# A change to a kernel

A Trainium2 kernel in raw Bass. Each change is traced through the code before it is run; then its result is given, and at the end why.

## The inputs

The reference program's inputs, by name, type and shape:

~~~text
L0_attn_inputs: float32 [4, 1024, 256]
L0_attn_attn_mask: bool [256, 256]
L0_attn_Wq: float32 [256, 256]
L0_attn_bq: float32 [256]
L0_attn_Wk: float32 [256, 256]
L0_attn_bk: float32 [256]
L0_attn_Wv: float32 [256, 256]
L0_attn_bv: float32 [256]
L0_attn_Wo: float32 [256, 256]
L0_attn_bo: float32 [256]
L0_attn_ln1_g: float32 [256]
L0_attn_ln1_b: float32 [256]
L0_attn_W1: float32 [256, 1024]
L0_attn_b1: float32 [1024]
L0_attn_W2: float32 [1024, 256]
L0_attn_b2: float32 [256]
L0_attn_ln2_g: float32 [256]
L0_attn_ln2_b: float32 [256]
L0_ffn_router_w: float32 [8, 256]
L0_ffn_expert_fc: float32 [8, 256, 1024]
L0_ffn_expert_proj: float32 [8, 256, 1024]
~~~

## The kernel

This version passes the check below. Parts that the changes do not touch are left out, as marked.

~~~python
from contextlib import ExitStack
import concourse.bass as bass
from concourse import mybir
ALU = mybir.AluOpType
ACT = mybir.ActivationFunctionType
F32 = mybir.dt.float32
I32 = mybir.dt.int32
AX_X = mybir.AxisListType.X
P = 128
B, L, D = 4, 1024, 256
TOK = B * L
H, DH = 16, 16
F = 1024
E, HD = 8, 1024
EPS_FLOW, EPS_LN = 1e-6, 1e-5
KT = D // P
T = 512
NC = T // P
G = TOK // T
GPB = L // T
NT = TOK // P
FT = F // P
HPT = P // DH
ROW = D + 4
SLOTS = NT + E - 1
FE = HD // P
UNDER_FFN = 3
NO_TOKEN = 1 << 20
class Event:
    def __init__(self, sem, per):
        self.sem, self.per = sem, per
    def wait(self, eng, g, k):
        value = g * self.per + k
        if not isinstance(value, int) or value > 0:
            eng.wait_ge(self.sem, value)
EVENTS = {
    "proj": 6, "sig": 4, "v": 2, "scan1": 4, "carry1": 1, "dot1": 2, "hs1": 1, "rden": 1, "cz": 1,
    "czt": 1, "cztc": 1, "bc1": 4, "scaled": 4, "scan2": 4, "carry2": 1, "dot2": 2, "hs2": 1, "cons": 1,
    "clip": 1, "exps": 2, "cum": 1, "csum": 1, "carry3": 1, "csr": 1, "comp0": 1, "comp": 1, "al0": 1,
    "al1": 1, "s3": 1, "s3t": 1, "s3tc": 1, "vp": NC, "bc3": 2, "qp": 2,
    "qm0": NC, "qm1": NC, "kt": NC, "ktc": NC, "s": 4 * NC, "sm": 4 * NC, "av": NC, "upd": NC, "sttmp": NC,
    "st": NC, "xatc": NC, "wo": NC, "xb": 1, "r1": NC, "bs1": NC, "ba1": NC, "ve1": NC, "rs1": NC, "n1": NC,
    "hg": NC, "h1": NC, "h1b": NC,
    "h1t": 2, "h1tc": 2, "w1": FT, "gelu": FT, "w2": FT, "r2": NC, "bs2": NC, "ba2": NC, "ve2": NC, "rs2": NC,
    "n2": NC, "lg2": NC, "l2": NC, "r3": NC, "bs3": NC, "ba3": NC, "ve3": NC, "rs3": NC, "xn": NC, "xr": NC,
    "xrt": NC, "xrtc": NC, "lgm": NC, "lg": NC,
}
SCHEDULE = [
    ("a_proj", 0), ("b_turn", 0), ("b_ffn", 0), ("a_dots1", 0), ("b_ffn", 1), ("a_share1", 0), ("b_ffn", 2),
    ("b_ffn", 3), ("a_dots2", 0), ("b_ffn", 4), ("a_comp", 0), ("a_share2", 0), ("b_ffn", 5), ("a_pairs", 0),
# ... lines 51 to 54 left out
]
def all_groups(eng, steps):
    def beside(ga, half, gb):
        for name, i in SCHEDULE:
            if name in steps:
                if name[0] == "a" and ga is not None:
                    steps[name](ga, half, i)
                if name[0] == "b" and gb is not None:
                    steps[name](gb, 1 - half, i)
    beside(0, 0, None)
    beside(1, 1, 0)
    with eng.Fori(1, G // 2) as i:
        beside(i * 2, 0, i * 2 - 1)
        beside(i * 2 + 1, 1, i * 2)
    beside(None, 0, G - 1)
def build(nc, x_d, xT_d, wqkvo_d, bq_d, bk_d, bv_d, bo_d, g1_d, be1_d, w1_d, b1_d, w2_d, b2_d, g2_d, be2_d,
          rw_d, fc_d, pj_d, out_d):
    ctx = ExitStack()
    with ctx:
        def sb(name, shape, dt=F32, stack=ctx):
            return stack.enter_context(nc.sbuf_tensor(name, shape, dt))
        def sem(name):
            return ctx.enter_context(nc.semaphore(name))
        ident = sb("ident", [P, P])
        upto = sb("upto", [P, P])
        before = sb("before", [P, P])
# ... lines 81 to 87 left out
        def s1(name, shape, dt=F32):
            return sb(name, shape, dt, part1)
# ... lines 90 to 99 left out
        r2, n2, lg2, l2, r3, xn = (s1(n, [P, 2, D]) for n in ("r2", "n2", "lg2", "l2", "r3", "xn"))
# ... lines 101 to 103 left out
        xrT = s1("xrT", [P, KT, P])
# ... lines 105 to 108 left out
        head_of = s1("head_of", [P, HPT])
# ... lines 110 to 116 left out
        kT = s1("kT", [P, KT, T])
        cc = s1("cc", [P, 2, KT, T])
        carry1, carry2 = s1("carry1", [P, 2 * KT]), s1("carry2", [P, 2 * KT])
        carry3 = s1("carry3", [P, H])
        rden = s1("rden", [P, 2, NC, H])
        cz, cz2 = s1("cz", [P, 2, NC, H]), s1("cz2", [P, 2, NC, H])
        czT, s3T = s1("czT", [P, P]), s1("s3T", [P, P])
        cons = s1("cons", [P, 2, NC, H])
        ex = s1("ex", [P, 2, NC, H])
        csum, csr, comp0 = (s1(n, [P, NC, H]) for n in ("csum", "csr", "comp0"))
        al0, al1 = s1("al0", [P, NC, H]), s1("al1", [P, NC, H])
        v = s1("v", [P, NC, D])
        vpad = s1("vpad", [P, NC, H // 2, 6 * DH])
        qm = s1("qm", [P, KT, HPT, P])
        sm = s1("sm", [P, 4, 4, P])
        ktok = s1("ktok", [P, 2, D])
        state, sttmp = s1("state", [P, KT, P]), s1("sttmp", [P, KT, P])
        xat = s1("xat", [P, 2, KT, P])
        xb = s1("xb", [P, NC, D])
        r1, n1, hg = s1("r1", [P, 2, D]), s1("n1", [P, 2, D]), s1("hg", [P, 2, D])
        part1.close()
        part2 = ExitStack()
        def s2(name, shape, dt=F32):
            return sb(name, shape, dt, part2)
# ... lines 141 to 152 left out
        place = s2("place", [P, NT, E])
        place_own, slot_f = s2("place_own", [P, NT, E]), s2("slot_f", [P, NT])
        slot = s2("slot", [P, NT], I32)
        passed, expert_f = s2("passed", [P, SLOTS, E]), s2("expert_f", [P, SLOTS])
        expert = s2("expert", [P, SLOTS], I32)
        we = s2("we", [P, E, 2, KT * HD])
        part2.close()
        bank = [ctx.enter_context(nc.psum_tensor(f"bank{n}", [P, 512], F32)) for n in range(8)]
        pa, ps0, ps1, pm, pc, pb, po0, po1 = bank
        SUMS, TURN, UPTO, TOTAL, ROUTE = 0, 128, 256, 320, 352
        BANK4 = [pa, ps0, ps1, pm]
        xs_d = nc.dram_tensor("routed_rows", [SLOTS * P, ROW], F32, kind="Internal").ap()
        ev = {name: Event(sem(name), per) for name, per in EVENTS.items()}
        S = {name: ev[name].sem for name in ev}
        weights_in, tables_in = sem("weights_in"), sem("tables_in")
        xT_in, x_in = [sem("xT_in0"), sem("xT_in1")], [sem("x_in0"), sem("x_in1")]
        masks, masks_done = sem("masks"), sem("masks_done")
        vector_ready = sem("vector_ready")
        apart_sem = sem("waits_apart")
        cleared = sem("cleared")
        experts_in = [sem(f"expert{e}_in") for e in range(E)]
# ... lines 174 to 178 left out
        M = {name: Event(sem("m_" + name), per) for name, per in {
            "turned": 1, "xsT": 1, "up": 2, "relu0": 1, "relu1": 1, "hturned": 2, "act": 2, "down": 1,
            "res": 1, "stats": 1, "aggr": 1, "vare": 1, "rstd": 1, "y": 1}.items()}
        block = ctx.enter_context(nc.Block())
        def apart(eng):
            eng.sem_inc(apart_sem, 1)
        def chunk(c):
            return slice(c * P, (c + 1) * P)
        def row(g, c):
            if isinstance(g, int):
                return xr[:, g * NC + c, 0:D]
            return xr[:, bass.ds(g * NC + c, 1), 0:D].rearrange("p a d -> p (a d)")
        def diag(c):
            return vpad[:, c].rearrange("p j (e k) -> p j e k", e=2)[:, :, :, 0:DH]
        fc = we[:, :, 0, :].rearrange("p e (k n) -> p e k n", k=KT)
        pj = we[:, :, 1, :].rearrange("p e (k n) -> p e k n", k=FE)
        def spread_q(eng, m, g, c):
            ev["qp"].wait(eng, g, m + 1)
            ev["s"].wait(eng, g, 4 * c - 2 + 2 * m)
            eng.tensor_tensor(qm[:, m], cc[:, 0, m, chunk(c)].unsqueeze(1).broadcast_to([P, HPT, P]),
                              head_of[:].unsqueeze(2).broadcast_to([P, HPT, P]), ALU.mult)\
                .then_inc(S[f"qm{m}"], 1)
        @block.sync
        def _(sp):
            sp.dma_start(wqkvo[:], wqkvo_d.rearrange("w (k p) n -> p w k n", p=P)).then_inc(weights_in, 16)
            for tile, src in ((bq, bq_d), (bk, bk_d), (b1, b1_d)):
                sp.dma_start(tile[:], src).then_inc(weights_in, 16)
            def load_xT(g, half):
                if not isinstance(g, int):
                    ev["proj"].wait(sp, g - 2, 6)
                sp.dma_start(xT[:, half], xT_d[:, :, g * T:g * T + T] if isinstance(g, int) else
                             xT_d[:, :, bass.ds(g * T, T)]).then_inc(xT_in[half], 16)
            def load_x(g, half):
                if not isinstance(g, int):
                    ev["r3"].wait(sp, g - 2, NC)
                src = x_d[:, g * NC:g * NC + NC] if isinstance(g, int) else x_d[:, bass.ds(g * NC, NC)]
                sp.dma_start(x[:, half], src).then_inc(x_in[half], 16)
# ... lines 216 to 227 left out
            for a in range(3):
                n = SLOTS // 3
                sp.dma_start(xs_d.rearrange("(s p) r -> p s r", p=P)[:, a * n:a * n + n, :],
                             empty[:].unsqueeze(1).broadcast_to([P, n, ROW])).then_inc(gone, 16)
            with sp.Fori(1, G // 2) as i:
                for half in range(2):
                    load_xT(i * 2 + half, half)
                    load_x(i * 2 + half, half)
            def load_expert(e):
                sp.dma_start(fc[:, e], fc_d[e].rearrange("(k p) n -> p k n", p=P)).then_inc(experts_in[e], 16)
                sp.dma_start(pj[:, e], pj_d[e].rearrange("(k p) n -> p k n", p=P)).then_inc(experts_in[e], 16)
# ... lines 239 to 246 left out
            def load_rows(t, s):
                j = t * 3 + s
                if not isinstance(t, int):
                    M["res"].wait(sp, j - 3, 1)
                    apart(sp)
                    sp.wait_ge(y_out[s], t * 16)
                    apart(sp)
                src = xs_d[j * P:j * P + P, :] if isinstance(j, int) else xs_d[bass.ds(j * P, P), :]
                sp.dma_start(xs[:, s], src).then_inc(xs_in[s], 16)
# ... lines 256 to 263 left out
        def _(pe):
# ... lines 265 to 290 left out
            def dots(g, ready, done):
                ev[ready].wait(pe, g, 2)
                for w in range(2):
                    for c in range(NC):
                        for m in range(KT):
                            at = SUMS + (w * NC + c) * H + m * HPT
                            last = nc.tensor.matmul(pc[:, at:at + HPT], cc[:, w, m, chunk(c)], head_of[:],
                                                    start=True, stop=True)
                last.then_inc(S[done], 1)
            def dots1(g, half, _):
                dots(g, "dot1", "hs1")
                ev["cz"].wait(pe, g, 1)
                nc.tensor.transpose(pc[:, TURN:TURN + P], cz[:].rearrange("p w c h -> p (w c h)"), ident[:])\
                    .then_inc(S["czt"], 1)
            def share1(g, half, _):
                ev["cztc"].wait(pe, g, 1)
                for n in range(4):
                    w, m = n // 2, n % 2
                    if n < 2:
                        ev["v"].wait(pe, g, n + 1)
                    else:
                        ev["sig"].wait(pe, g, n + 1)
                    for c in range(NC):
                        last = nc.tensor.matmul(BANK4[n][:, chunk(c)], share[:, w * NC + c, m, :], czT[:],
                                                start=True, stop=True)
                    last.then_inc(S["bc1"], 1)
            def dots2(g, half, _):
                dots(g, "dot2", "hs2")
# ... lines 319 to 333 left out
            def share2(g, half, _):
                ev["s3tc"].wait(pe, g, 1)
                for m in range(KT):
                    ev["scaled"].wait(pe, g, m + 1)
                    for c in range(NC):
                        last = nc.tensor.matmul(BANK4[m][:, chunk(c)], share[:, c, m, :], s3T[:],
                                                start=True, stop=True)
                    last.then_inc(S["bc3"], 1)
            def pairs(g, half, c):
                if c == 0:
                    ev["scaled"].wait(pe, g, 4)
                else:
                    ev["xatc"].wait(pe, g, c)
                for m in range(KT):
                    last = nc.tensor.transpose(pm[:, chunk(m)], kT[:, m, chunk(c)], ident[:])
                last.then_inc(S["kt"], 1)
                for m in range(KT):
                    ev[f"qm{m}"].wait(pe, g, c + 1)
                    for i, dst in enumerate((ps0, ps1)):
                        if c == 0 and m == 0 and i == 0:
                            ev["qp"].wait(pe, g, 2)
                        elif m == 0 and i == 0:
                            ev["sttmp"].wait(pe, g, c)
                        else:
                            ev["sm"].wait(pe, g, 4 * c + 2 * m + i - 1)
                        nc.tensor.matmul(dst[:], kT[:, m, chunk(c)],
                                         qm[:, m, 4 * i:4 * i + 4, :].rearrange("p h t -> p (h t)"),
                                         start=True, stop=True).then_inc(S["s"], 1)
            def mix(g, half, c):
                fresh = half == 0 and c == 0
                ev["ktc"].wait(pe, g, c + 1)
                if not fresh:
                    ev["st"].wait(pe, g, c)
                    for m in range(KT):
                        nc.tensor.matmul(pm[:, chunk(m)], state[:, m, :], cc[:, 0, m, chunk(c)],
                                         start=(m == 0), stop=False, skip_group_check=True)
                ev["vp"].wait(pe, g, c + 1)
                for m in range(KT):
                    for j in range(HPT // 2):
                        if j % 2 == 0:
                            ev["sm"].wait(pe, g, 4 * c + 2 * m + j // 2 + 1)
                        for e in range(2):
                            last = nc.tensor.matmul(
                                pm[32 * j:32 * j + 32, chunk(m)], vpad[:, c, 4 * m + j, 32 * e:32 * e + 32],
                                sm[:, 2 * m + j // 2, 2 * (j % 2) + e, :],
                                start=(fresh and m == 0 and e == 0), stop=False, skip_group_check=True)
                last.then_inc(S["av"], 1)
                for m in range(KT):
                    last = nc.tensor.matmul(ps0[:, chunk(m)], ktok[:, c % 2, chunk(m)],
                                            diag(c)[:, 4 * m:4 * m + 4], start=True, stop=True,
                                            skip_group_check=True)
                last.then_inc(S["upd"], 1)
                ev["xatc"].wait(pe, g, c + 1)
                if c == 0:
                    ev["qp"].wait(pe, g, 1)
                else:
                    ev["r1"].wait(pe, g, c)
                for m in range(KT):
                    last = nc.tensor.matmul(pa[:, 0:D], xat[:, c % 2, m, :], wo[:, m, :],
                                            start=(m == 0), stop=(m == KT - 1))
                last.then_inc(S["wo"], 1)
            def turn(g, half, _):
                ev["h1"].wait(pe, g, NC)
                for m in range(KT):
                    if m == 0:
                        ev["xrtc"].wait(pe, g - 1, NC)
                    else:
                        ev["h1tc"].wait(pe, g, 1)
                    for c in range(NC):
                        last = nc.tensor.transpose(pb[:, chunk(c)], h1[:, half, c, chunk(m)], ident[:])
                    last.then_inc(S["h1t"], 1)
            def ffn(g, half, f):
                if f < FT:
                    if f == 0:
                        ev["h1tc"].wait(pe, g, 2)
                    else:
                        ev["gelu"].wait(pe, g, f)
                    for k in range(KT):
                        last = nc.tensor.matmul(pb[:], w1[:, k, chunk(f)], h1T[:, k, :], start=(k == 0),
                                                stop=(k == KT - 1))
                    last.then_inc(S["w1"], 1)
                if f > 0:
                    ev["gelu"].wait(pe, g, f)
                    if f == 1:
                        ev["r2"].wait(pe, g - 1, NC)
                    for c in range(NC):
                        last = nc.tensor.matmul((po0, po1)[c // 2][:, (c % 2) * D:(c % 2) * D + D],
                                                hT[:, (f - 1) % 2, chunk(c)], w2[:, f - 1, :],
                                                start=(f == 1 and c % 2 == 0), stop=(f == FT),
                                                skip_group_check=True)
                    last.then_inc(S["w2"], 1)
            def route(g, half, c):
                ev["xn"].wait(pe, g, c + 1)
                if c == 0:
                    ev["gelu"].wait(pe, g, FT)
                ev["xrtc"].wait(pe, g, c)
                for m in range(KT):
                    last = nc.tensor.transpose(pb[:, chunk(m)], xn[:, c % 2, chunk(m)], ident[:])
                last.then_inc(S["xrt"], 1)
            def logit(g, half, c):
                ev["xrtc"].wait(pe, g, c + 1)
                ev["lg"].wait(pe, g, c)
                for m in range(KT):
                    last = nc.tensor.matmul(pc[:, ROUTE:ROUTE + E], xrT[:, m, :],
                                            rw[:, m, :], start=(m == 0), stop=(m == KT - 1))
                last.then_inc(S["lgm"], 1)
            pe.wait_ge(tables_in, 16 * 10)
            all_groups(pe, {"a_proj": project, "a_dots1": dots1, "a_share1": share1, "a_dots2": dots2,
                            "a_comp": comp, "a_share2": share2, "a_pairs": pairs, "a_mix": mix,
                            "b_turn": turn, "b_ffn": ffn, "b_route": route, "b_logit": logit})
            pe.wait_ge(rt, R_ONEHOT)
            flat = onehot[:].rearrange("p t e -> p (t e)")
            nc.tensor.matmul(pa[:, 0:NT * E], before[:], flat, start=True, stop=True)
            nc.tensor.matmul(ps0[:, 0:NT * E], ones[:], flat, start=True, stop=True).then_inc(sums_up, 1)
            h_bank, ht_bank, x_bank, o_bank = (ps0, ps1), (pm, pc), pa, pb
            def turn_rows(t, s):
                j = t * 3 + s
                pe.wait_ge(xs_in[s], t * 16 + 16)
                M["xsT"].wait(pe, j - 1, 1)
                for m in range(KT):
                    last = nc.tensor.transpose(x_bank[:, chunk(m)], xs[:, s, chunk(m)], ident[:])
                last.then_inc(M["turned"].sem, 1)
            def expert_of(j):
                at = expert[0:1, j:j + 1] if isinstance(j, int) else expert[0:1, bass.ds(j, 1)]
                return pe.value_load(at, min_val=0, max_val=E - 1)
            def up(j, e):
                M["xsT"].wait(pe, j, 1)
                for n in range(2):
                    M[f"relu{n}"].wait(pe, j - 1, 1)
                    for k in range(KT):
                        last = nc.tensor.matmul(h_bank[n][:], xsT[:, k, :], fc[:, bass.ds(e, 1), k, n * 512:n * 512 + 512].rearrange("p a n -> p (a n)"),
                                                start=(k == 0), stop=(k == KT - 1))
                    last.then_inc(M["up"].sem, 1)
            def down(j, e):
                M["act"].wait(pe, j, 2)
                M["res"].wait(pe, j - 1, 1)
                for f in range(FE):
                    last = nc.tensor.matmul(o_bank[:, 0:D], actT[:, f, :], pj[:, bass.ds(e, 1), f, :].rearrange("p a n -> p (a n)"),
                                            start=(f == 0), stop=(f == FE - 1))
                last.then_inc(M["down"].sem, 1)
            def turn_hidden(j):
                for n in range(2):
                    M[f"relu{n}"].wait(pe, j, 1)
                    M["act"].wait(pe, j - 1, n + 1)
                    for f in range(4):
                        last = nc.tensor.transpose(ht_bank[n][:, chunk(f)], relu[:, chunk(4 * n + f)], ident[:])
                    last.then_inc(M["hturned"].sem, 1)
# ... lines 481 to 502 left out
        def _(act):
            act.wait_ge(weights_in, 16 * 4)
            act.wait_ge(tables_in, 16 * 10)
            def squash(g, half, _):
                for n in range(4):
                    ev["proj"].wait(act, g, n + 1)
                    dst, bias, m = (qT, bq, n) if n < 2 else (kT, bk, n - 2)
                    nc.scalar.activation(dst[:, m, :], BANK4[n][:], ACT.Sigmoid, bias=bias[:, m:m + 1])\
                        .then_inc(S["sig"], 1)
            def take_share1(g, half, _):
                ev["czt"].wait(act, g, 1)
                nc.scalar.activation(czT[:], pc[:, TURN:TURN + P], ACT.Copy).then_inc(S["cztc"], 1)
            def exps(g, half, _):
                ev["cons"].wait(act, g, 1)
                ev["clip"].wait(act, g, 1)
                nc.scalar.activation(ex[:, 0], cons[:, 0], ACT.Exp, scale=-1.0).then_inc(S["exps"], 1)
                nc.scalar.activation(ex[:, 1], cons[:, 1], ACT.Exp).then_inc(S["exps"], 1)
            def take_share2(g, half, _):
                ev["s3t"].wait(act, g, 1)
                nc.scalar.activation(s3T[:], pc[:, TURN:TURN + P], ACT.Copy).then_inc(S["s3tc"], 1)
            def take_k(g, half, c):
                ev["kt"].wait(act, g, c + 1)
                ev["upd"].wait(act, g, c - 1)
                nc.scalar.activation(ktok[:, c % 2, :], pm[:, 0:D], ACT.Copy).then_inc(S["ktc"], 1)
            def take_x(g, half, c):
                ev["av"].wait(act, g, c + 1)
                ev["wo"].wait(act, g, c - 1)
                nc.scalar.activation(two_flat(xat, c % 2), pm[:, 0:D], ACT.Copy).then_inc(S["xatc"], 1)
            def two_flat(tile, n):
                return tile[:, n].rearrange("p a b -> p (a b)")
            def take_h(g, half, _):
                for m in range(KT):
                    ev["h1t"].wait(act, g, m + 1)
                    nc.scalar.activation(h1T[:, m, :], pb[:], ACT.Copy).then_inc(S["h1tc"], 1)
            def gelu(g, half, f):
                if f == FT:
                    return
                ev["w1"].wait(act, g, f + 1)
                ev["w2"].wait(act, g, f - 1)
                nc.scalar.activation(hT[:, f % 2, :], pb[:], ACT.Gelu, bias=b1[:, f:f + 1])\
                    .then_inc(S["gelu"], 1)
            def take_row(g, half, c):
                ev["xn"].wait(act, g, c + 1)
                nc.scalar.activation(row(g, c), xn[:, c % 2], ACT.Copy).then_inc(S["xr"], 1)
                ev["xrt"].wait(act, g, c + 1)
                ev["lgm"].wait(act, g, c)
                nc.scalar.activation(xrT[:].rearrange("p a b -> p (a b)"), pb[:, 0:D], ACT.Copy)\
                    .then_inc(S["xrtc"], 1)
            all_groups(act, {"a_proj": squash, "a_dots1": take_share1, "a_dots2": exps, "a_comp": take_share2,
                             "a_pairs": take_k, "a_mix": take_x, "b_turn": take_h, "b_ffn": gelu,
                             "b_route": take_row})
            def take_rows(j):
                M["turned"].wait(act, j, 1)
                M["up"].wait(act, j - 1, 2)
                nc.scalar.activation(xsT[:].rearrange("p a b -> p (a b)"), pa[:, 0:D], ACT.Copy)\
                    .then_inc(M["xsT"].sem, 1)
            def hidden(j, last):
                M["up"].wait(act, j, 2)
                M["hturned"].wait(act, j - 1, 2)
                nc.scalar.activation(relu[:, 512:1024], ps1[:], ACT.Relu).then_inc(M["relu1"].sem, 1)
                if not last:
                    take_rows(j + 1)
                M["down"].wait(act, j - 1, 1)
                for n, src in enumerate((pm, pc)):
                    M["hturned"].wait(act, j, n + 1)
                    nc.scalar.activation(actT[:, 4 * n:4 * n + 4, :].rearrange("p f t -> p (f t)"), src[:],
                                         ACT.Square).then_inc(M["act"].sem, 1)
            take_rows(0)
            hidden(0, False)
# ... lines 572 to 575 left out
        def _(pool):
            made = [0]
            def make(ins):
                made[0] += 1
                ins.then_inc(masks, 1)
                pool.wait_ge(masks, made[0])
            def keep_where(ap, op, base, pattern, fill=0.0):
                make(nc.gpsimd.affine_select(out=ap, in_=ap, compare_op=op, fill=fill, base=base,
                                             pattern=pattern, channel_multiplier=1))
# ... lines 585 to 590 left out
            keep_where(upto[:], ALU.is_gt, 0, [[-1, P]], fill=1.0)
            make(nc.gpsimd.memset(before[:], 0.0))
            keep_where(before[:], ALU.is_ge, 0, [[-1, P]], fill=1.0)
            for tile, inner in ((same_head, DH), (head_of, 1)):
                view = tile[:].rearrange("p (h d) -> p h d", d=inner)
                make(nc.gpsimd.memset(tile[:], 1.0))
                keep_where(view, ALU.is_ge, 0, [[-DH, HPT], [0, inner]])
                make(nc.gpsimd.affine_select(out=view, in_=view, compare_op=ALU.is_ge, fill=0.0, base=DH - 1,
                                             pattern=[[DH, HPT], [0, inner]], channel_multiplier=-1))
            make(nc.gpsimd.memset(share[:], 0.0))
            view = share[:].rearrange("p a m (h d) -> p a (m h) d", d=DH)
            keep_where(view, ALU.not_equal, 0, [[-H, 2 * NC], [-1, H], [0, DH]], fill=1.0)
            make(nc.gpsimd.iota(normal_i[:], [[P, L // P]], base=1, channel_multiplier=1))
            make(nc.gpsimd.tensor_copy(normal[:], normal_i[:]))
            make(nc.gpsimd.iota(early_i[:], [[1, E]], base=-E, channel_multiplier=0))
            make(nc.gpsimd.tensor_copy(early[:], early_i[:]))
            make(nc.gpsimd.iota(tile_at_i[:], [[P, SLOTS]], base=0, channel_multiplier=0))
            make(nc.gpsimd.tensor_copy(tile_at[:], tile_at_i[:]))
            make(nc.gpsimd.memset(vpad[:], 0.0))
# ... lines 610 to 614 left out
            pool.sem_inc(cleared, 1)
            pool.wait_ge(tables_in, 16 * 10)
            def add_bo(g, half, _):
                pool.wait_ge(x_in[half], (g - half) * 8 + 16)
                ev["r1"].wait(pool, g - 1, NC)
                nc.gpsimd.tensor_tensor(xb[:], x[:, half], bo[:].unsqueeze(1).broadcast_to([P, NC, D]), ALU.add)\
                    .then_inc(S["xb"], 1)
            def rsqrt(g, n, c):
                ev[f"ve{n + 1}"].wait(pool, g, c + 1)
                nc.gpsimd.tensor_tensor(rstd[:, n, c % 2], vare[:, n, c % 2], minus_half[:], ALU.pow)\
                    .then_inc(S[f"rs{n + 1}"], 1)
            def norm1(g, half, c):
                rsqrt(g, 0, c)
                ev["n1"].wait(pool, g, c + 1)
                ev["h1"].wait(pool, g, c - 1)
                nc.gpsimd.tensor_tensor(hg[:, c % 2], n1[:, c % 2], g1[:], ALU.mult).then_inc(S["hg"], 1)
                ev["hg"].wait(pool, g, c + 1)
                nc.gpsimd.tensor_tensor(h1[:, half, c], hg[:, c % 2], be1[:], ALU.add).then_inc(S["h1"], 1)
                ev["h1"].wait(pool, g, c + 1)
                nc.gpsimd.tensor_tensor(h1b[:, half, c], h1[:, half, c], b2[:], ALU.add).then_inc(S["h1b"], 1)
            def norm2(g, half, c):
                if c == NC:
                    rsqrt(g, 2, c - 1)
                    return
                rsqrt(g, 1, c)
                if c > 0:
                    rsqrt(g, 2, c - 1)
                ev["n2"].wait(pool, g, c + 1)
                ev["l2"].wait(pool, g, c - 1)
                nc.gpsimd.tensor_tensor(lg2[:, c % 2], n2[:, c % 2], g2[:], ALU.mult).then_inc(S["lg2"], 1)
                ev["lg2"].wait(pool, g, c + 1)
                ev["r3"].wait(pool, g, c - 1)
                nc.gpsimd.tensor_tensor(l2[:, c % 2], lg2[:, c % 2], be2[:], ALU.add).then_inc(S["l2"], 1)
            def spread_next(g, half, c):
                if c == 0:
                    spread_q(pool, 1, g, 0)
                if c + 1 < NC:
                    spread_q(pool, 1, g, c + 1)
            all_groups(pool, {"a_proj": add_bo, "a_pairs": spread_next, "a_mix": norm1, "b_tail": norm2})
            pool.wait_ge(rt, R_DONE)
            pool.wait_ge(gone, 16 * 3)
            for t in range(NT):
                nc.gpsimd.indirect_dma_start(
                    out=xs_d, out_offset=bass.IndirectOffsetOnAxis(ap=slot[:, t:t + 1], axis=0),
                    in_=xr[:, t, :], in_offset=None).then_inc(scattered, 16)
            def store(t, s):
                M["vare"].wait(pool, t * 3 + s, 1)
                nc.gpsimd.tensor_tensor(mrstd[:, s], mvare[:, s], minus_half[:], ALU.pow).then_inc(M["rstd"].sem, 1)
                M["y"].wait(pool, t * 3 + s, 1)
                apart(pool)
                nc.gpsimd.indirect_dma_start(
                    out=out_d, out_offset=bass.IndirectOffsetOnAxis(ap=xs[:].bitcast(I32)[:, s, D:D + 1], axis=0),
                    in_=y[:, s], in_offset=None, bounds_check=TOK - 1, oob_is_err=False).then_inc(y_out[s], 16)
            with pool.Fori(0, SLOTS // 3) as t:
                for s in range(3):
                    store(t, s)
        @block.vector
        def _(dve):
# ... lines 673 to 675 left out
            dve.wait_ge(tables_in, 16 * 10)
            def scan(dst, src, start, done):
                nc.vector.tensor_tensor_scan(dst, ones_t[:], src, start, ALU.mult, ALU.add).then_inc(S[done], 1)
            def dot(w, other, done):
                flat = cc[:, w].rearrange("p m t -> p (m t)")
                nc.vector.scalar_tensor_tensor(flat, other[:].rearrange("p m t -> p (m t)"), EPS_FLOW, flat,
                                               ALU.add, ALU.mult).then_inc(S[done], 1)
            def begin(g, half, _):
                ev["sig"].wait(dve, g, 4)
                ev["upd"].wait(dve, g - 1, NC)
                for w in range(2):
                    for m in range(KT):
# ... lines 688 to 701 left out
            def normal_of(tile, half, lead):
                t = tile[:, half * NC:half * NC + NC]
                if lead:
                    return t.unsqueeze(1).unsqueeze(3).broadcast_to([P, lead, NC, H])
                return t.unsqueeze(2).broadcast_to([P, NC, H])
            def share1(g, half, _):
                ev["hs1"].wait(dve, g, 1)
                nc.vector.reciprocal(rden[:].rearrange("p w c h -> p (w c h)"), pc[:, SUMS:SUMS + 2 * NC * H])\
                    .then_inc(S["rden"], 1)
                ev["rden"].wait(dve, g, 1)
                nc.vector.tensor_tensor(cz[:], rden[:], normal_of(normal, half, 2), ALU.mult).then_inc(S["cz"], 1)
            def scaled(g, half, _):
                for n in range(4):
# ... lines 715 to 729 left out
            def conserve(g, half, _):
                ev["hs2"].wait(dve, g, 1)
                nc.vector.tensor_tensor(cons[:], pc[:, SUMS:SUMS + 2 * NC * H].rearrange(
                    "p (w c h) -> p w c h", w=2, c=NC), normal_of(rnormal, half, 2), ALU.mult)\
                    .then_inc(S["cons"], 1)
                ev["cons"].wait(dve, g, 1)
                nc.vector.tensor_scalar(cons[:, 1], cons[:, 1], 1.0, -1.0, ALU.min, ALU.max)\
                    .then_inc(S["clip"], 1)
            def scale_q(g, half, _):
                ev["exps"].wait(dve, g, 2)
                nc.vector.tensor_scalar(al0[:], ex[:, 0], 1.0, None, ALU.add).then_inc(S["al0"], 1)
                ev["al0"].wait(dve, g, 1)
                nc.vector.reciprocal(al1[:], al0[:]).then_inc(S["al1"], 1)
# ... lines 743 to 745 left out
                if half == 0:
                    nc.vector.tensor_copy(csum[:], sums).then_inc(S["csum"], 1)
                else:
                    nc.vector.tensor_tensor(csum[:], sums, carry3[:].unsqueeze(1).broadcast_to([P, NC, H]),
                                            ALU.add).then_inc(S["csum"], 1)
                ev["csum"].wait(dve, g, 1)
                nc.vector.tensor_copy(carry3[:], pc[:, TOTAL:TOTAL + H]).then_inc(S["carry3"], 1)
                nc.vector.reciprocal(csr[:], csum[:]).then_inc(S["csr"], 1)
                ev["csr"].wait(dve, g, 1)
                nc.vector.tensor_tensor(comp0[:], ex[:, 1], csr[:], ALU.mult).then_inc(S["comp0"], 1)
                ev["comp0"].wait(dve, g, 1)
                nc.vector.tensor_tensor(cz2[:, 1], comp0[:], normal_of(normal, half, 0), ALU.mult)\
                    .then_inc(S["comp"], 1)
                ev["comp"].wait(dve, g, 1)
                nc.vector.tensor_tensor(cz2[:, 0], rden[:, 0], al1[:], ALU.mult).then_inc(S["s3"], 1)
                for c in range(NC):
                    nc.vector.tensor_tensor(
                        diag(c), v[:, c].rearrange("p (j e d) -> p j e d", e=2, d=DH),
                        cz2[:, 1, c].rearrange("p (j e) -> p j e", e=2).unsqueeze(3).broadcast_to(
                            [P, H // 2, 2, DH]), ALU.mult).then_inc(S["vp"], 1)
            def scaled_q(g, half, _):
                for m in range(KT):
                    ev["bc3"].wait(dve, g, m + 1)
                    nc.vector.tensor_tensor(cc[:, 0, m], BANK4[m][:], qT[:, m], ALU.mult).then_inc(S["qp"], 1)
            def pairs(g, half, c):
                if c == 0:
                    spread_q(dve, 0, g, 0)
                ev["av"].wait(dve, g, c)
                for n in range(4):
                    ev["s"].wait(dve, g, 4 * c + n + 1)
                    nc.vector.tensor_tensor(sm[:, n], (ps0, ps1)[n % 2][:].rearrange("p (h t) -> p h t", h=4),
                                            upto[:].unsqueeze(1).broadcast_to([P, 4, P]), ALU.mult)\
                        .then_inc(S["sm"], 1)
                if c + 1 < NC:
                    spread_q(dve, 0, g, c + 1)
            def norm(g, k, n, src, dst, c, done):
                nc.vector.bn_stats(bst[:, n, c % 2], src).then_inc(S[f"bs{n + 1}"], 1)
                ev[f"bs{n + 1}"].wait(dve, g, k)
                apart(dve)
                nc.vector.bn_aggr(mv[:, n, c % 2], bst[:, n, c % 2]).then_inc(S[f"ba{n + 1}"], 1)
                ev[f"ba{n + 1}"].wait(dve, g, k)
                nc.vector.tensor_scalar(vare[:, n, c % 2], mv[:, n, c % 2, 1:2], EPS_LN, None, ALU.add)\
                    .then_inc(S[f"ve{n + 1}"], 1)
                ev[f"rs{n + 1}"].wait(dve, g, k)
                nc.vector.tensor_scalar(dst, src, mv[:, n, c % 2, 0:1], rstd[:, n, c % 2], ALU.subtract, ALU.mult)\
                    .then_inc(S[done], 1)
            def mix(g, half, c):
                ev["upd"].wait(dve, g, c + 1)
                nc.vector.tensor_tensor(sttmp[:], ps0[:, 0:D].rearrange("p (m n) -> p m n", m=KT),
                                        same_head[:].unsqueeze(1).broadcast_to([P, KT, P]), ALU.mult)\
                    .then_inc(S["sttmp"], 1)
                ev["sttmp"].wait(dve, g, c + 1)
                if half == 0 and c == 0:
                    nc.vector.tensor_copy(state[:], sttmp[:]).then_inc(S["st"], 1)
                else:
                    nc.vector.tensor_tensor(state[:], state[:], sttmp[:], ALU.add).then_inc(S["st"], 1)
                ev["xb"].wait(dve, g, 1)
                ev["wo"].wait(dve, g, c + 1)
                nc.vector.tensor_tensor(r1[:, c % 2], pa[:, 0:D], xb[:, c], ALU.add)\
                    .then_inc(S["r1"], 1)
                ev["r1"].wait(dve, g, c + 1)
                ev["hg"].wait(dve, g, c - 1)
                norm(g, c + 1, 0, r1[:, c % 2], n1[:, c % 2], c, "n1")
            def tail(g, half, c):
                if c < NC:
                    ev["w2"].wait(dve, g, FT)
                    ev["h1b"].wait(dve, g, c + 1)
                    nc.vector.tensor_tensor(r2[:, c % 2], (po0, po1)[c // 2][:, (c % 2) * D:(c % 2) * D + D],
                                            h1b[:, half, c], ALU.add).then_inc(S["r2"], 1)
                    ev["r2"].wait(dve, g, c + 1)
                    ev["lg2"].wait(dve, g, c - 1)
                    norm(g, c + 1, 1, r2[:, c % 2], n2[:, c % 2], c, "n2")
# ... lines 818 to 821 left out
                        .then_inc(S["r3"], 1)
                    ev["r3"].wait(dve, g, d + 1)
                    ev["xr"].wait(dve, g, d - 1)
                    ev["xrt"].wait(dve, g, d - 1)
                    norm(g, d + 1, 2, r3[:, d % 2], xn[:, d % 2], d, "xn")
            def take_logits(g, half, c):
                ev["lgm"].wait(dve, g, c + 1)
                at = logits[:, g * NC + c, :] if isinstance(g, int) else logits[:, bass.ds(g * NC + c, 1), :]\
                    .rearrange("p a e -> p (a e)")
                nc.vector.tensor_copy(at, pc[:, ROUTE:ROUTE + E])\
                    .then_inc(S["lg"], 1)
            all_groups(dve, {"a_proj": begin, "a_dots1": share1, "a_share1": scaled, "a_dots2": conserve,
                             "a_comp": scale_q, "a_share2": scaled_q, "a_pairs": pairs, "a_mix": mix,
                             "b_tail": tail, "b_logit": take_logits})
            steps = [0]
            def step(ins):
                steps[0] += 1
                ins.then_inc(rt, 1)
                dve.wait_ge(rt, steps[0])
            def over_e(tile):
                return tile[:].unsqueeze(2).broadcast_to([P, NT, E])
            def over_t(tile):
                return tile[:].unsqueeze(1).broadcast_to([P, NT, E])
            ev["lg"].wait(dve, G - 1, NC)
            ev["lgm"].wait(dve, G - 1, NC)
            step(nc.vector.tensor_reduce(best[:], logits[:], AX_X, ALU.max))
# ... lines 848 to 875 left out
            def relu0(j):
                M["up"].wait(dve, j, 1)
                M["hturned"].wait(dve, j - 1, 1)
                nc.vector.tensor_scalar(relu[:, 0:512], ps0[:], 0.0, None, ALU.max).then_inc(M["relu0"].sem, 1)
            def finish(t, s):
                j = t * 3 + s
                M["down"].wait(dve, j, 1)
                dve.wait_ge(xs_in[s], t * 16 + 16)
                nc.vector.tensor_tensor(res[:, s], pb[:, 0:D], xs[:, s, 0:D], ALU.add).then_inc(M["res"].sem, 1)
                M["res"].wait(dve, j, 1)
                nc.vector.bn_stats(mst[:, s], res[:, s]).then_inc(M["stats"].sem, 1)
# ... lines 887 to 908 left out
R_ONEHOT = 5
R_DONE = R_ONEHOT + 1 + E + 11 + 3
_INS = ["x", "xT", "wqkvo", "bq", "bk", "bv", "bo", "g1", "be1", "w1", "b1", "w2", "b2", "g2", "be2", "rw", "fc", "pj"]
def kernel(**inputs):
# ... lines 913 to 916 left out
    rows = a["L0_attn_inputs"].reshape(TOK, D)
    def columns(vector):
        return vector.reshape(-1, P).T
# ... lines 920 to 933 left out
    args = [nc.dram_tensor(n, arrays[n].shape, mybir.dt.from_np(arrays[n].dtype), kind="ExternalInput").ap()
            for n in arrays]
    out = nc.dram_tensor("out_rows", [TOK, D], F32, kind="ExternalOutput").ap()
# ... lines 937 to 940 left out
~~~

## The check

Each version is built for the chip and then run in the instruction-level simulator with its race detector on. The run must end, and the outputs must be finite and agree with the reference within bounds. A version can fail by a data race, a semaphore race, a deadlock, NaN or inf, wrong values, a read of memory that it has not written, or a refusal by the build. The simulator fills memory that was never written with NaN and refuses most reads of bytes that still belong to an earlier tile.

## Change 1, to the kernel above

~~~diff
--- before.py
+++ after.py
@@ -38,7 +38,7 @@
     "czt": 1, "cztc": 1, "bc1": 4, "scaled": 4, "scan2": 4, "carry2": 1, "dot2": 2, "hs2": 1, "cons": 1,
     "clip": 1, "exps": 2, "cum": 1, "csum": 1, "carry3": 1, "csr": 1, "comp0": 1, "comp": 1, "al0": 1,
     "al1": 1, "s3": 1, "s3t": 1, "s3tc": 1, "vp": NC, "bc3": 2, "qp": 2,
-    "qm0": NC, "qm1": NC, "kt": NC, "ktc": NC, "s": 4 * NC, "sm": 4 * NC, "av": NC, "upd": NC, "sttmp": NC,
+    "qm0": KT, "qm1": KT, "kt": NC, "ktc": NC, "s": 4 * NC, "sm": 4 * NC, "av": NC, "upd": NC, "sttmp": NC,
     "st": NC, "xatc": NC, "wo": NC, "xb": 1, "r1": NC, "bs1": NC, "ba1": NC, "ve1": NC, "rs1": NC, "n1": NC,
     "hg": NC, "h1": NC, "h1b": NC,
     "h1t": 2, "h1tc": 2, "w1": FT, "gelu": FT, "w2": FT, "r2": NC, "bs2": NC, "ba2": NC, "ve2": NC, "rs2": NC,
@@ -127,7 +127,8 @@
         al0, al1 = s1("al0", [P, NC, H]), s1("al1", [P, NC, H])
         v = s1("v", [P, NC, D])
         vpad = s1("vpad", [P, NC, H // 2, 6 * DH])
-        qm = s1("qm", [P, KT, HPT, P])
+        parity = s1("parity", [P, 2])
+        qm = s1("qm", [P, 2, KT, T])
         sm = s1("sm", [P, 4, 4, P])
         ktok = s1("ktok", [P, 2, D])
         state, sttmp = s1("state", [P, KT, P]), s1("sttmp", [P, KT, P])
@@ -161,6 +162,7 @@
         pa, ps0, ps1, pm, pc, pb, po0, po1 = bank
         SUMS, TURN, UPTO, TOTAL, ROUTE = 0, 128, 256, 320, 352
         BANK4 = [pa, ps0, ps1, pm]
+        PAIR4 = [ps0, ps1, pa, pc]
         xs_d = nc.dram_tensor("routed_rows", [SLOTS * P, ROW], F32, kind="Internal").ap()
         ev = {name: Event(sem(name), per) for name, per in EVENTS.items()}
         S = {name: ev[name].sem for name in ev}
@@ -192,12 +194,6 @@
             return vpad[:, c].rearrange("p j (e k) -> p j e k", e=2)[:, :, :, 0:DH]
         fc = we[:, :, 0, :].rearrange("p e (k n) -> p e k n", k=KT)
         pj = we[:, :, 1, :].rearrange("p e (k n) -> p e k n", k=FE)
-        def spread_q(eng, m, g, c):
-            ev["qp"].wait(eng, g, m + 1)
-            ev["s"].wait(eng, g, 4 * c - 2 + 2 * m)
-            eng.tensor_tensor(qm[:, m], cc[:, 0, m, chunk(c)].unsqueeze(1).broadcast_to([P, HPT, P]),
-                              head_of[:].unsqueeze(2).broadcast_to([P, HPT, P]), ALU.mult)\
-                .then_inc(S[f"qm{m}"], 1)
         @block.sync
         def _(sp):
             sp.dma_start(wqkvo[:], wqkvo_d.rearrange("w (k p) n -> p w k n", p=P)).then_inc(weights_in, 16)
@@ -347,18 +343,24 @@
                 for m in range(KT):
                     last = nc.tensor.transpose(pm[:, chunk(m)], kT[:, m, chunk(c)], ident[:])
                 last.then_inc(S["kt"], 1)
-                for m in range(KT):
-                    ev[f"qm{m}"].wait(pe, g, c + 1)
-                    for i, dst in enumerate((ps0, ps1)):
-                        if c == 0 and m == 0 and i == 0:
-                            ev["qp"].wait(pe, g, 2)
-                        elif m == 0 and i == 0:
-                            ev["sttmp"].wait(pe, g, c)
-                        else:
-                            ev["sm"].wait(pe, g, 4 * c + 2 * m + i - 1)
-                        nc.tensor.matmul(dst[:], kT[:, m, chunk(c)],
-                                         qm[:, m, 4 * i:4 * i + 4, :].rearrange("p h t -> p (h t)"),
-                                         start=True, stop=True).then_inc(S["s"], 1)
+                if c == 0:
+                    ev["qp"].wait(pe, g, 2)
+                    ev["csum"].wait(pe, g, 1)
+                    ev["carry3"].wait(pe, g, 1)
+                    for par in range(2):
+                        ev[f"qm{par}"].wait(pe, g, KT)
+                else:
+                    ev["sttmp"].wait(pe, g, c)
+                    ev["r1"].wait(pe, g, c)
+                    ev["sm"].wait(pe, g, 4 * c)
+                for m in range(KT):
+                    for i in range(4):
+                        rows = slice(32 * i, 32 * i + 32)
+                        last = nc.tensor.matmul(PAIR4[i][:, m * 2 * P:(m + 1) * 2 * P], kT[rows, m, chunk(c)],
+                                                qm[rows, :, m, chunk(c)], start=True, stop=True,
+                                                skip_group_check=True)
+                        if m == KT - 1:
+                            last.then_inc(S["s"], 1)
             def mix(g, half, c):
                 fresh = half == 0 and c == 0
                 ev["ktc"].wait(pe, g, c + 1)
@@ -370,12 +372,12 @@
                 ev["vp"].wait(pe, g, c + 1)
                 for m in range(KT):
                     for j in range(HPT // 2):
-                        if j % 2 == 0:
-                            ev["sm"].wait(pe, g, 4 * c + 2 * m + j // 2 + 1)
+                        if m == 0:
+                            ev["sm"].wait(pe, g, 4 * c + j + 1)
                         for e in range(2):
                             last = nc.tensor.matmul(
                                 pm[32 * j:32 * j + 32, chunk(m)], vpad[:, c, 4 * m + j, 32 * e:32 * e + 32],
-                                sm[:, 2 * m + j // 2, 2 * (j % 2) + e, :],
+                                sm[:, j, 2 * m + e, :],
                                 start=(fresh and m == 0 and e == 0), stop=False, skip_group_check=True)
                 last.then_inc(S["av"], 1)
                 for m in range(KT):
@@ -384,10 +386,7 @@
                                             skip_group_check=True)
                 last.then_inc(S["upd"], 1)
                 ev["xatc"].wait(pe, g, c + 1)
-                if c == 0:
-                    ev["qp"].wait(pe, g, 1)
-                else:
-                    ev["r1"].wait(pe, g, c)
+                ev["sm"].wait(pe, g, 4 * c + 3)
                 for m in range(KT):
                     last = nc.tensor.matmul(pa[:, 0:D], xat[:, c % 2, m, :], wo[:, m, :],
                                             start=(m == 0), stop=(m == KT - 1))
@@ -427,6 +426,7 @@
                 if c == 0:
                     ev["gelu"].wait(pe, g, FT)
                 ev["xrtc"].wait(pe, g, c)
+                ev["lg"].wait(pe, g, c - 1)
                 for m in range(KT):
                     last = nc.tensor.transpose(pb[:, chunk(m)], xn[:, c % 2, chunk(m)], ident[:])
                 last.then_inc(S["xrt"], 1)
@@ -434,7 +434,7 @@
                 ev["xrtc"].wait(pe, g, c + 1)
                 ev["lg"].wait(pe, g, c)
                 for m in range(KT):
-                    last = nc.tensor.matmul(pc[:, ROUTE:ROUTE + E], xrT[:, m, :],
+                    last = nc.tensor.matmul(pb[:, ROUTE:ROUTE + E], xrT[:, m, :],
                                             rw[:, m, :], start=(m == 0), stop=(m == KT - 1))
                 last.then_inc(S["lgm"], 1)
             pe.wait_ge(tables_in, 16 * 10)
@@ -520,6 +520,12 @@
             def take_share2(g, half, _):
                 ev["s3t"].wait(act, g, 1)
                 nc.scalar.activation(s3T[:], pc[:, TURN:TURN + P], ACT.Copy).then_inc(S["s3tc"], 1)
+            def split_q(g, half, _):
+                for m in range(KT):
+                    ev["qp"].wait(act, g, m + 1)
+                    ev["s"].wait(act, g - 1, 4 * NC)
+                    nc.scalar.activation(qm[:, 0, m], cc[:, 0, m], ACT.Copy, scale=parity[:, 0:1])\
+                        .then_inc(S["qm0"], 1)
             def take_k(g, half, c):
                 ev["kt"].wait(act, g, c + 1)
                 ev["upd"].wait(act, g, c - 1)
@@ -549,7 +555,7 @@
                 nc.scalar.activation(xrT[:].rearrange("p a b -> p (a b)"), pb[:, 0:D], ACT.Copy)\
                     .then_inc(S["xrtc"], 1)
             all_groups(act, {"a_proj": squash, "a_dots1": take_share1, "a_dots2": exps, "a_comp": take_share2,
-                             "a_pairs": take_k, "a_mix": take_x, "b_turn": take_h, "b_ffn": gelu,
+                             "a_share2": split_q, "a_pairs": take_k, "a_mix": take_x, "b_turn": take_h, "b_ffn": gelu,
                              "b_route": take_row})
             def take_rows(j):
                 M["turned"].wait(act, j, 1)
@@ -597,6 +603,9 @@
                 keep_where(view, ALU.is_ge, 0, [[-DH, HPT], [0, inner]])
                 make(nc.gpsimd.affine_select(out=view, in_=view, compare_op=ALU.is_ge, fill=0.0, base=DH - 1,
                                              pattern=[[DH, HPT], [0, inner]], channel_multiplier=-1))
+            make(nc.gpsimd.tensor_tensor(parity[:], head_of[:, 0:2], head_of[:, 2:4], ALU.add))
+            for e in range(4, HPT, 2):
+                make(nc.gpsimd.tensor_tensor(parity[:], parity[:], head_of[:, e:e + 2], ALU.add))
             make(nc.gpsimd.memset(share[:], 0.0))
             view = share[:].rearrange("p a m (h d) -> p a (m h) d", d=DH)
             keep_where(view, ALU.not_equal, 0, [[-H, 2 * NC], [-1, H], [0, DH]], fill=1.0)
@@ -645,12 +654,14 @@
                 ev["lg2"].wait(pool, g, c + 1)
                 ev["r3"].wait(pool, g, c - 1)
                 nc.gpsimd.tensor_tensor(l2[:, c % 2], lg2[:, c % 2], be2[:], ALU.add).then_inc(S["l2"], 1)
-            def spread_next(g, half, c):
-                if c == 0:
-                    spread_q(pool, 1, g, 0)
-                if c + 1 < NC:
-                    spread_q(pool, 1, g, c + 1)
-            all_groups(pool, {"a_proj": add_bo, "a_pairs": spread_next, "a_mix": norm1, "b_tail": norm2})
+            def split_q(g, half, _):
+                for m in range(KT):
+                    ev["qp"].wait(pool, g, m + 1)
+                    ev["s"].wait(pool, g - 1, 4 * NC)
+                    apart(pool)
+                    nc.gpsimd.tensor_scalar(qm[:, 1, m], cc[:, 0, m], parity[:, 1:2], None, ALU.mult)\
+                        .then_inc(S["qm1"], 1)
+            all_groups(pool, {"a_proj": add_bo, "a_share2": split_q, "a_mix": norm1, "b_tail": norm2})
             pool.wait_ge(rt, R_DONE)
             pool.wait_ge(gone, 16 * 3)
             for t in range(NT):
@@ -768,16 +779,12 @@
                     ev["bc3"].wait(dve, g, m + 1)
                     nc.vector.tensor_tensor(cc[:, 0, m], BANK4[m][:], qT[:, m], ALU.mult).then_inc(S["qp"], 1)
             def pairs(g, half, c):
-                if c == 0:
-                    spread_q(dve, 0, g, 0)
                 ev["av"].wait(dve, g, c)
                 for n in range(4):
                     ev["s"].wait(dve, g, 4 * c + n + 1)
-                    nc.vector.tensor_tensor(sm[:, n], (ps0, ps1)[n % 2][:].rearrange("p (h t) -> p h t", h=4),
+                    nc.vector.tensor_tensor(sm[:, n], PAIR4[n][:].rearrange("p (h t) -> p h t", h=4),
                                             upto[:].unsqueeze(1).broadcast_to([P, 4, P]), ALU.mult)\
                         .then_inc(S["sm"], 1)
-                if c + 1 < NC:
-                    spread_q(dve, 0, g, c + 1)
             def norm(g, k, n, src, dst, c, done):
                 nc.vector.bn_stats(bst[:, n, c % 2], src).then_inc(S[f"bs{n + 1}"], 1)
                 ev[f"bs{n + 1}"].wait(dve, g, k)
@@ -828,7 +835,7 @@
                 ev["lgm"].wait(dve, g, c + 1)
                 at = logits[:, g * NC + c, :] if isinstance(g, int) else logits[:, bass.ds(g * NC + c, 1), :]\
                     .rearrange("p a e -> p (a e)")
-                nc.vector.tensor_copy(at, pc[:, ROUTE:ROUTE + E])\
+                nc.vector.tensor_copy(at, pb[:, ROUTE:ROUTE + E])\
                     .then_inc(S["lg"], 1)
             all_groups(dve, {"a_proj": begin, "a_dots1": share1, "a_share1": scaled, "a_dots2": conserve,
                              "a_comp": scale_q, "a_share2": scaled_q, "a_pairs": pairs, "a_mix": mix,
~~~

### Trace

1. Hunks in order.
 - EVENTS: `qm0`, `qm1` go from NC=4 to KT=2 per group.
 - Buffers: `parity` [P,2] is added; `qm` becomes [P,2,KT,T].
 - `PAIR4 = [ps0, ps1, pa, pc]` is added.
 - `spread_q` is deleted.
 - PE `pairs`: 32-row matmuls into four banks, new waits, four `s` increments per c.
 - PE `mix`: new `sm` waits and indices; the `qp`/`r1` waits before `wo` become `sm` at 4c+3.
 - PE `route` gains `lg` c-1; `logit` moves from pc to pb columns 352:360.
 - ACT gains `split_q` (half 0 of `qm`) at `a_share2`.
 - Pool builds `parity`; `spread_next` gives way to `split_q` (half 1).
 - DVE `pairs` loses `spread_q` and reads `PAIR4`; `take_logits` reads pb.

2. Space and counts. `qm` was 2·8·128 = 2048 floats per partition and is now 2·2·512 = 2048. `parity` adds 8 bytes. Each `split_q` increments its `qm` semaphore twice per group, matching `ev[f"qm{par}"].wait(pe, g, KT)` with per=2: 2, 4, then 2g+2.

3. Does parity select the right heads? Pool adds `head_of` columns 0:2 and 2:4, then 4:6 and 6:8. Column 0 marks even heads and column 1 odd heads. Rows 32i..32i+31 hold heads 2i and 2i+1. With `kT[rows, m, chunk(c)]` stationary, columns m·256+par·128+t of bank i hold head 2i+par of half m. DVE views the bank as h = 2m+par; `mix` reads `sm[:, j, 2 * m + e, :]` with `vpad[:, c, 4 * m + j, ...]`. The head indices agree.

4. Row-tile legality. Operands start at partitions 0, 32, 64, 96, and the Trainium skill's TensorE page allows those. Its PSUM page says different row tiles must not write one bank at once; here bank i receives only row tile i. Two `start=True` matmuls per bank clear bits but not data, and neither accumulates, so the first half survives.

5. `s`: for c=0, increments come only at m=1, giving 1..4 for banks ps0, ps1, pa, pc. DVE waits 1..4 in that order. Matmuls complete in program order by the TensorE page, so m=0 is covered. For c=3 the values are 13..16.

6. Bank reuse by pairs. At c=0, `qp` 2 covers the reads of pa and ps0 by `scaled_q`, `csum` and `carry3` cover DVE reads of pc, and `s3tc`, awaited in `share2`, covers ACT's read. At c=1, `sttmp` 1, `r1` 1 and `sm` 4 cover ps0, pa and all four score banks. `r1` c needs `wo` c from mix c-1, as `sttmp` c already needed `upd` c; no new cycle is formed. Before `wo` at c, `sm` has reached 4c+4 through the j loop at m=0, so pa's scores are read; r1's earlier read was awaited in `pairs`. The next group's `dots` writes pc only after PE itself awaited the last `sm`.

7. `split_q` reuse. It overwrites `qm` after `s` (g-1, 16), so all earlier readers finished; g=0 gives value 0 and no wait. It reads `cc[:, 0, m]` after `qp` m+1. DVE's next `begin` waits `upd` (g-1, NC), which PE increments after awaiting `qm`, so `cc` is safe. ACT's pointer scale and Pool's SBUF operands are legal. `parity` precedes `share` on Pool; the lines that publish the masks are left out.

8. pb now holds both `xrt` transposes (0:256) and logits (352:360). Within a group: `logit(c)` waits `xrtc` c+1 and `lg` c. The new wait in `route(c)`, `lg` c-1, covers the logit read of index c-2 only. If `logit(c-1)` precedes `route(c)` on PE, the DVE read of logits c-1 and PE's transpose into that bank are unordered. If it follows, `take_row(c)` waits `lgm` c and then reads pb, while `take_logits(c-1)` also waits `lgm` c and reads pb. The PSUM page counts ACT and DVE reads of one bank and quadrant as a collision. In both orders some same-bank pair lacks a wait; the order itself lies in left-out SCHEDULE lines.

9. What writes pb after the last logit of a group? The next step is `turn(g)`, whose waits before its m=0 transposes are `h1` (g, NC) and `ev["xrtc"].wait(pe, g - 1, NC)`. It then transposes into `pb[:, chunk(c)]`, c=0..3, all 512 columns, so 352:360 is overwritten. The reader there is `take_logits(g-1, 3)` on DVE, signalled by `lg` (g-1, 4). `turn` has no `lg` wait, and the last `logit` awaited only `lg` (g-1, 3).

10. Could another chain supply it? `xrtc` (g-1, 4) comes from ACT after `lgm` 3 and `xn` 4; neither follows the last DVE logit read. `h1` (g, 4) comes from Pool after `n1` (g, 4), DVE's `mix(g, 3)`. That chain closes the gap only if `b_logit` 3 stands before `a_mix` 3 in the schedule, which is not printed. Previously logits sat in pc, and the next pc writer, `dots1`, waits `dot1` from DVE work after the logit read; that cover does not reach `turn`, which comes before `a_dots1`. `project` stands between and is left out.

11. Concrete trip: group 0's b work runs beside a of group 1. Then `project(2)` and `turn(1)` run. PE issues `logit(0, 3)`, raises `lgm` to 4, and later `turn(1)` needs `h1` = 8 and `xrtc` = 4. DVE may still owe the copy from pb 352:360. With `b_logit` 3 late in the schedule, as its dependence on tail and route suggests, PE's overwrite and the read are unordered.

12. Weighing. Arithmetic, counts, legality and the new score banks close. The exposed place is pb: `turn` overwriting the last logits without `lg`, and same-bank ACT/DVE or PE/DVE accesses inside the routing steps. These are data races rather than a hang. The hidden schedule may close the first, so the forecast is a race with real doubt.

Verdict before the run: it fails with a data race (chance of passing: 36 in 100).

### Result

The version failed with a data race.

~~~text
PsumBankConflict: PSUM bank conflict (core 0): DVE READ(bank5) and the earlier PE WRITE(bank5) both use PSUM bank 5, partitions 0-31, and nothing orders them: the earlier instruction is PE instruction #460 and engine DVE is only synchronized with PE instructions through #458.
Prior Instruction I-830 :  PE Matmult out=[dt.float32@bank5_set+128:[[512, 128], [1, 128]]] in=[dt.float32@ident_set:[[128, 128], [1, 128]], dt.float32@xn_set+384:[[512, 128], [1, 128]]] start_tensor_calc=True stop_tensor_calc=True is_transpose=True tile_size=(128, 128) tile_position=(0, 0)  update:S[xrt]++1
Current Instruction I-4712 : DVE TensorCopy wait:S[lgm]>=1 out=[dt.float32@logits_set:[[256, 128], [1, 8]]] in=[dt.float32@bank5_set+352:[[512, 128], [1, 8]]]  update:S[lg]++1
~~~

## Trying a fix

Step 8 found it, in its first order: I-830 is `route(0, half, 1)`, PE #460, past the `logit(0)` matmul #458 covered by `lgm` 1. `route(c)` must await `lg` c, which also orders `take_row(c)`. `turn`, step 9's same slip, needs `lg` (g-1, NC).

~~~diff
--- before.py
+++ after.py
@@ -397,4 +397,5 @@
                     if m == 0:
                         ev["xrtc"].wait(pe, g - 1, NC)
+                        ev["lg"].wait(pe, g - 1, NC)
                     else:
                         ev["h1tc"].wait(pe, g, 1)
@@ -427,5 +428,5 @@
                     ev["gelu"].wait(pe, g, FT)
                 ev["xrtc"].wait(pe, g, c)
-                ev["lg"].wait(pe, g, c - 1)
+                ev["lg"].wait(pe, g, c)
                 for m in range(KT):
                     last = nc.tensor.transpose(pb[:, chunk(m)], xn[:, c % 2, chunk(m)], ident[:])
~~~

Each transpose into `pb` now follows the copy of the previous logits, in `route` and in `turn`; ACT's later read follows through `xrt`. Counts stay unchanged, and group 0 gives `turn` a value of zero. A deadlock would need `route(c)` before `logit(c-1)` for a later c; the message shows the opposite for c=1, and the left-out schedule likely repeats it. Wrong values or a later race could still have been hidden. Chance of passing: 85 in 100.

The patched version passed the check.

The run confirms the `route` cure; the patched version was not run on a chip. Its end also settles the guess about left-out lines: with `route(c)` before `logit(c-1)`, PE would deadlock. "A deadlock would need" names one way only: a `tail` that waits for the `xrt` of that `route(c)` and stands before `take_logits(c-1)` on DVE would close a cycle too. "`turn`, step 9's same slip, needs" is unproven: it rests on left-out lines, and no run tested that wait alone.

## Why change 1 failed

The deciding rule, from the Trainium skill's PSUM page, is that two engines are kept apart by bank and quadrant, so disjoint columns give no protection. Before the change the logits stood in `pc`, apart from the transposes in `pb`. A chip would be harmed if the accesses overlap: the page gives `PSUM_COLLISION` and wrong read data.

The trace in hindsight. Step 8 decided it, and the message settled its doubt about order. One sentence of step 8 goes too far: where `logit(c-1)` precedes `route(c)`, the wait on `xn` c+1 would order the pair if DVE's `tail` made that `xn` after `take_logits(c-1)`, so "In both orders" does not follow from the printed lines; the message shows that this cover is absent here. Steps 9 to 11, the overwrite by `turn`, rest on left-out SCHEDULE lines and on `project`, and no run showed that race; step 12 put it ahead of the pair reported. The patched version orders it in any case by `lg` (g-1, NC), and its `lg` c in `route(c)` also puts ACT's read of `pb` in `take_row(c)` after DVE's copy, through `xrt`.

To carry over. When a result moves to another PSUM bank, list that bank's every writer and reader, and check that each guarding count includes the last access that must come first: here `lg` c-1 left out the copy of logits c-1, and at g=0, c=1 it was no wait at all.
